# A change to a kernel

A Trainium2 kernel in raw Bass. Each change is traced through the code before it is run; then its result is given, and at the end why.

## The inputs

From the reference program:

~~~python
kernel_name = 'mk_prb_d2_jaxref_r8_6604c0'
~~~

The reference program's inputs, by name, type and shape:

~~~text
L0_attn_x: float32 [16, 512, 128]
L0_attn_W: float32 [128, 128]
L0_attn_k_norm_w: float32 [8]
L0_attn_o_norm_w: float32 [128]
L0_attn_o_norm_b: float32 [128]
L0_attn_eta_raw: float32 [16]
L0_attn_lam_logit: float32 [16]
L0_ffn_w1_w: float32 [512, 128]
L0_ffn_w1_s: float32 [512]
L0_ffn_w2_w: float32 [512, 128]
L0_ffn_w2_s: float32 [512]
L0_ffn_h1_w: float32 [512, 512]
L0_ffn_h1_s: float32 [512]
L0_ffn_h2_w: float32 [512, 512]
L0_ffn_h2_s: float32 [512]
L0_ffn_w3_w: float32 [128, 512]
L0_ffn_w3_s: float32 [128]
L1_attn_Wq: float32 [128, 128]
L1_attn_bq: float32 [128]
L1_attn_Wk: float32 [128, 128]
L1_attn_bk: float32 [128]
L1_attn_Wv: float32 [128, 128]
L1_attn_bv: float32 [128]
L1_attn_Wo: float32 [128, 128]
L1_attn_bo: float32 [128]
L1_attn_gamma: float32 [16]
L1_ffn_W: float32 [128, 128]
L1_ffn_b: float32 [128]
L1_ffn_V_r: float32 [128, 32]
L1_ffn_C: float32 [128, 32]
~~~

## The kernel

This version passes the check below. Parts that the changes do not touch are left out, as marked.

~~~python
import concourse.bass as bass
from concourse import mybir
from contextlib import ExitStack
F32 = mybir.dt.float32
F32R = mybir.dt.float32r
I32 = mybir.dt.int32
ALU = mybir.AluOpType
ACT = mybir.ActivationFunctionType
AX = mybir.AxisListType
B, L, D = 16, 512, 128
H, DH = 16, 8
HID = 512
P = 128
NT = L // P
NB = HID // P
RANK = 32
ROW = 32
G = B * H // P
BG = B // G
BLK = 4
SEG = 64
BSEG = SEG // BLK
# ... lines 23 to 26 left out
def build(nc, io, out):
    scr = {}
    for name in ("xnT", "P", "K", "R", "fac", "W"):
        scr[name] = nc.dram_tensor("scratch_" + name, [B, P, L], F32).ap()
    scr["xf"] = nc.dram_tensor("scratch_xf", [B, L, D], F32).ap()
# ... lines 32 to 38 left out
def constants(nc, ctx):
    c = Tiles()
    def sb(name, shape, dt=F32):
        return ctx.enter_context(nc.sbuf_tensor(name, shape, dt))
    c.ident = sb("ident", [P, P])
# ... lines 44 to 46 left out
    c.w_hi = sb("w_hi", [P, NW, P], F32R)
    c.w_lo = sb("w_lo", [P, NW, P], F32R)
    c.w3 = sb("w3", [P, NB, P])
    c.ws_t = sb("ws_t", [P, P])
# ... lines 51 to 70 left out
    c.first_p = sb("first_p", [P, G, DH, SEG])
    c.first_k = sb("first_k", [P, G, DH, SEG])
    c.first_r = sb("first_r", [P, DH, G, SEG])
    c.first_x = sb("first_x", [P, L])
    c.first_xt = sb("first_xt", [P, NT, P])
    return c
class Sequence:
    def __init__(self, turn, off):
        self.turn, self.off, self.slot = turn, off, off % 2
    def count(self, each, more):
        if self.turn is None:
            return self.off * each + more
        return self.turn * (2 * each) + (self.off * each + more)
    def stores(self):
        if self.turn is None:
            return 16 * (self.off // 2 + 1)
        return self.turn * 16 + 16 * (self.off // 2 + 1)
    def row(self, more=0):
        return bass.ds(self.count(1, more), 1)
def at(s, stage, *more):
    if s is not None:
        stage(s, *more)
def prepare(nc, io, scr, c):
    ctx = ExitStack()
    NSEG = L // SEG
    PLACES = [P, BLK - 1, NSEG, (BLK - 1) * BSEG]
    SWEEPS = 2 * (BLK - 1)
    with ctx:
        def sb(name, shape, dt=F32):
            return ctx.enter_context(nc.sbuf_tensor("p_" + name, shape, dt))
        def sem(name):
            return ctx.enter_context(nc.semaphore("p_" + name))
# ... lines 103 to 106 left out
        def pb(name):
            return ctx.enter_context(nc.psum_tensor("p_" + name, [P, NT, P], F32))
        tile = [P, NT, P]
        x_in = two("x", tile)
# ... lines 111 to 116 left out
        keys_t = sb("keys", tile)
        xnT, kT = two("xnT", [P, L]), two("kT", [P, L])
        k2 = sb("k2", [P, L])
        fac, kout = two("fac", [P, L]), two("kout", [P, L])
        prod = sb("prod", PLACES)
        coup = two("coup", PLACES)
        rr, pp = two("rr", [P, L]), two("pp", [P, L])
        tmp_p = sb("tmp_p", [P, BLK - 1, NSEG, BSEG])
        ps_x, ps_k, ps_s, ps_f = pb("ps_x"), pb("ps_k"), pb("ps_s"), pb("ps_f")
        ps_n = ctx.enter_context(nc.psum_tensor("p_ps_n", [P, BLK - 1, L], F32))
        ps_t = ctx.enter_context(nc.psum_tensor("p_ps_t", [P, L], F32))
        in_ps = ps_n[:, :, 0:NSEG * (BLK - 1) * BSEG].rearrange("p d (s n) -> p d s n", s=NSEG)
        tmp_r = ps_t[:, 0:(BLK - 1) * NSEG * BSEG].rearrange("p (d s b) -> p d s b", d=BLK - 1, s=NSEG)
        x_ready = two_sems("x_ready")
# ... lines 131 to 134 left out
        x_tr, k_tr, xT_ok, kT_ok = sem("x_tr"), sem("k_tr"), sem("xT_ok"), sem("kT_ok")
        s_mm, r_in = sem("s_mm"), sem("r_in")
        k2_ok, f_mm, fac_ok = sem("k2_ok"), sem("f_mm"), sem("fac_ok")
        prod_ok, n_mm, coup_ok = sem("prod_ok"), sem("n_mm"), sem("coup_ok")
        p_in, kout_ok = sem("p_in"), sem("kout_ok")
        r_step, p_step = sem("r_step"), sem("p_step")
        st_x, st_f, st_k, st_r, st_p = (two_sems("st_x"), two_sems("st_f"), two_sems("st_k"), two_sems("st_r"),
                                        two_sems("st_p"))
        nat12 = sb("nat12", [P, 2, NB, P])
        nath = sb("nath", [P, 2, NB, HID])
        nat3, nat_ws = sb("nat3", [P, HID]), sb("nat_ws", [P, P])
        par, work = sb("par", [P, 3]), sb("work", [P, 16])
        ones, o_bias, o_hi, s3 = sb("ones", [P, P]), sb("o_bias", [P, P]), sb("o_hi", [2 * ROW, P], F32R), sb("s3", [P, P])
        peak, ftmp = sb("peak", [P, 1]), sb("ftmp", [1, 2])
        const_done, pool_chain, vec, zeroed = sem("const"), sem("pool_chain"), sem("vec"), sem("zeroed")
        mat_in = [sem(f"mat_in{i}") for i in range(5)]
        small_in, scales_in, later_in, ws_in = sem("small_in"), sem("scales_in"), sem("later_in"), sem("ws_in")
        ws_tr, ws_ok, exps, factors_ok = sem("ws_tr"), sem("ws_ok"), sem("exps"), sem("factors_ok")
        tr_done, hi_done, lo_done, w3_done = sem("tr"), sem("hi"), sem("lo"), sem("w3")
        peak_done, peak_tr = sem("peak_done"), sem("peak_tr")
        first_in = sem("first_in")
        mats = [(nat12[:, 0, :, :], io["L0_ffn_w1_w"].rearrange("(o p) i -> p o i", p=P)),
                (nat12[:, 1, :, :], io["L0_ffn_w2_w"].rearrange("(o p) i -> p o i", p=P)),
                (nath[:, 0, :, :], io["L0_ffn_h1_w"].rearrange("(o p) i -> p o i", p=P)),
                (nath[:, 1, :, :], io["L0_ffn_h2_w"].rearrange("(o p) i -> p o i", p=P)),
                (nat3[:, :], io["L0_ffn_w3_w"])]
        groups = [[nat12[:, w, j, :] for j in range(NB)] for w in range(2)]
        groups += [[nath[:, w, o, i * P:(i + 1) * P] for o in range(NB)] for w in range(2) for i in range(NB)]
# ... lines 163 to 172 stand in the diff
                  (c.knw[:, :], io["L0_attn_k_norm_w"].unsqueeze(0).to_broadcast([H, DH]))]
        SMALL = 16 * len(small)
        scales = [(dst[:, :], io[name].rearrange("(o p) -> p o", p=P))
                  for dst, name in ((c.s1, "L0_ffn_w1_s"), (c.s2, "L0_ffn_w2_s"), (c.t1, "L0_ffn_h1_s"), (c.t2, "L0_ffn_h2_s"))]
        scales += [(s3[:, :], io["L0_ffn_w3_s"].partition_broadcast(P))]
        scales += [(o_bias[row:row + 1, :], io["L0_attn_o_norm_b"].unsqueeze(0)) for row in (0, ROW)]
        SCALES = 16 * len(scales)
        second_ins = [(c.squares[:, n, :], io[name])
                 for n, name in enumerate(("L1_attn_Wq", "L1_attn_Wk", "L1_attn_Wv", "L1_attn_Wo", "L1_ffn_W"))]
        second_ins += [(c.rank[:, 0, :], io["L1_ffn_V_r"]), (c.rank[:, 1, :], io["L1_ffn_C"])]
        second_ins += [(c.biases[:, n, :], io[name].partition_broadcast(P))
                  for n, name in enumerate(("L1_attn_bq", "L1_attn_bk", "L1_attn_bv", "L1_attn_bo", "L1_ffn_b"))]
        second_ins += [(c.gamma[:, :], io["L1_attn_gamma"].unsqueeze(1).to_broadcast([H, DH])),
                  (c.ow[:, :], io["L0_attn_o_norm_w"].partition_broadcast(P))]
        LATER = 16 * len(second_ins)
# ... lines 188 to 190 left out
            return ap.rearrange("p (s i b) -> p i s b", i=BLK, b=BSEG)
        def later(d):
            return slice(d * BSEG, BLK * BSEG)
        def earlier(d):
            return slice(0, (BLK - d) * BSEG)
        def sweep(eng, n, ap, couplings, tmp, step, j):
            rest = BLK - 1 - j
            if j > 0:
                eng.wait_ge(step, n.count(SWEEPS, 2 * SWEEPS + 2 * j))
            eng.tensor_tensor(tmp[:, 0:rest, :, :], couplings[:, 0:rest, :, j * BSEG:(j + 1) * BSEG],
                              by_place(ap)[:, j:j + 1, :, :].to_broadcast([P, rest, NSEG, BSEG]), ALU.mult).then_inc(step, 1)
# ... lines 202 to 210 stand in the diff
                def load(s):
                    if s.off >= 2:
# ... lines 213 to 265 stand in the diff
            def _(pool):
                def per_place(factors):
                    return factors[:, :].unsqueeze(1).unsqueeze(3).to_broadcast([P, NSEG, BLK, BSEG])
                def scaled(n):
# ... lines 270 to 293 stand in the diff
                pool.memset(c.eps_ln[:, :], LN_EPS)
                pool.memset(c.eps_rms[:, :], F32_EPS).then_inc(pool_chain, 1)
                pool.wait_ge(pool_chain, 4)
                pool.affine_select(out=c.ident[:, :], in_=c.ident[:, :], compare_op=ALU.not_equal, fill=1.0,
# ... lines 298 to 301 left out
                pool.affine_select(out=heads, in_=heads, compare_op=ALU.is_ge, fill=0.0,
                                   base=0, pattern=[[-DH, H], [0, DH]], channel_multiplier=1).then_inc(pool_chain, 1)
                pool.wait_ge(const_done, 1)
                pool.tensor_copy(c.by_place[:, :].rearrange("p (s i b) -> p s i b", i=BLK, b=BSEG),
                                 c.ident[:, :].rearrange("p (s b i) -> p s i b", i=BLK, b=BSEG)).then_inc(const_done, 1)
                pool.wait_ge(pool_chain, 5)
                pool.affine_select(out=heads, in_=heads, compare_op=ALU.is_ge, fill=0.0,
                                   base=DH - 1, pattern=[[DH, H], [0, DH]], channel_multiplier=-1).then_inc(const_done, 1)
# ... lines 310 to 319 stand in the diff
                    act.wait_ge(stat_ok, l.count(1, 1))
                    act.activation(std[:, :], mv[:, :, 1], ACT.Sqrt, bias=c.eps_ln[:, :]).then_inc(std_ok, 1)
                def norm(l):
                    act.wait_ge(nm_ok, l.count(1, 1))
                    act.wait_ge(x_tr, l.count(1, 1))
                    for t in range(NT):
                        ins = act.activation(xn[l.slot][:, t, :], x_in[l.slot][:, t, :], ACT.Identity,
                                             scale=rstd[:, t:t + 1], bias=nm[:, t:t + 1])
                    ins.then_inc(xn_ok, 1)
                def square(l):
                    act.wait_ge(ssq_ok, l.count(1, 1))
                    act.wait_ge(xn_ok, l.count(1, 1))
                    act.activation(sq[:, :, :], xn[l.slot][:, :, :], ACT.Square).then_inc(sq_ok, 1)
                def root_mean(m):
# ... lines 334 to 340 stand in the diff
                    act.wait_ge(prod_ok, m.count(1, 1))
                    act.wait_ge(kout_ok, m.count(1, 1))
                    act.wait_ge(p_in, m.count(1, 1))
                    act.wait_ge(k_tr, m.count(1, 2))
# ... lines 345 to 351 stand in the diff
                    act.wait_ge(kT_ok, n.count(1, 2))
                    act.activation(k2[:, :], kT[n.slot][:, :], ACT.Square).then_inc(k2_ok, 1)
                def couplings(n):
                    act.wait_ge(p_step, n.count(SWEEPS, SWEEPS))
                    act.wait_ge(n_mm, n.count(1, 2))
                    for d in range(1, BLK):
# ... lines 358 to 410 stand in the diff
                    dve.wait_ge(x_ready[l.slot], l.stores())
                    for t in range(NT):
                        ins = dve.bn_stats(stats[:, t, :], x_in[l.slot][:, t, :])
                    ins.then_inc(stat, 1)
                def aggregate(l):
                    dve.wait_ge(stat, l.count(1, 1))
                    dve.sem_inc(aggregating, 1)
# ... lines 418 to 420 left out
                def scale(l):
                    dve.wait_ge(std_ok, l.count(1, 1))
                    dve.reciprocal(rstd[:, :], std[:, :]).then_inc(rstd_ok, 1)
                def offset(l):
# ... lines 425 to 427 left out
                def square_sums(m):
# ... lines 429 to 432 left out
                def inverse_rms(m):
                    dve.wait_ge(rms_ok, m.count(1, 2))
                    dve.reciprocal(rrms[:, :], rms[:, :]).then_inc(rrms_ok, 1)
                def keys(m):
                    dve.wait_ge(k_tr, m.count(1, 1))
                    dve.wait_ge(rrms_ok, m.count(1, 1))
                    dve.tensor_tensor(keys_t[:, :, :].rearrange("p t (h k) -> p (t h) k", h=H),
                                      xn[m.slot][:, :, :].rearrange("p t (h k) -> p (t h) k", h=H),
                                      rrms[:, :].unsqueeze(2).to_broadcast([P, NT * H, DH]), ALU.mult).then_inc(keys_ok, 1)
                def products(n):
                    dve.wait_ge(n_mm, n.count(1, 1))
                    dve.wait_ge(kT_ok, n.count(1, 2))
                    raw = by_seg(ps_k[:, :, :].rearrange("p a b -> p (a b)"))
                    k = by_seg(kT[n.slot][:, :])
                    for d in range(1, BLK):
                        ins = dve.scalar_tensor_tensor(out=prod[:, d - 1, :, earlier(d)], in0=raw[:, :, later(d)],
                                                       scalar=c.cfac[:, d - 1:d], in1=k[:, :, earlier(d)],
                                                       op0=ALU.mult, op1=ALU.mult)
# ... lines 451 to 483 stand in the diff
                    chain[0] += 1
                    ins.then_inc(vec, 1)
                    dve.wait_ge(vec, chain[0])
                def head_factors():
                    dve.wait_ge(exps, 1)
                    dve.wait_ge(small_in, SMALL)
                    link(dve.tensor_scalar_add(work[:, 5:6], work[:, 0:1], 1.0))
                    link(dve.tensor_scalar_add(work[:, 6:7], work[:, 2:3], 1.0))
                    link(dve.reciprocal(work[:, 3:4], work[:, 5:6]))
                    link(dve.reciprocal(work[:, 4:5], work[:, 6:7]))
                    link(dve.tensor_scalar(work[:, 7:8], work[:, 3:4], -1.0, 1.0, ALU.mult, ALU.add))
                    link(dve.tensor_tensor(work[:, 8:9], work[:, 7:8], work[:, 1:2], ALU.mult))
                    link(dve.tensor_scalar(c.gate[:, :], work[:, 8:9], 1.0 / DH, None, ALU.mult))
                    link(dve.memset(c.kfac[:, 3:4], 1.0))
                    link(dve.tensor_scalar(c.pfac[:, 0:1], c.gate[:, :], work[:, 3:4], None, ALU.mult))
                    for i in range(1, BLK):
                        link(dve.tensor_scalar(c.pfac[:, i:i + 1], c.pfac[:, i - 1:i], work[:, 3:4], None, ALU.mult))
                        link(dve.tensor_scalar(c.kfac[:, 3 - i:4 - i], c.kfac[:, 4 - i:5 - i], work[:, 3:4], None, ALU.mult))
                    link(dve.tensor_scalar(c.cfac[:, :], c.pfac[:, 0:BLK - 1], c.knw[:, :], None, ALU.mult))
                    link(dve.tensor_tensor(work[:, 9:10], work[:, 4:5], work[:, 4:5], ALU.mult))
                    dve.tensor_tensor(c.lam4[:, :], work[:, 9:10], work[:, 9:10], ALU.mult).then_inc(factors_ok, 1)
                def over_tiles(rows):
                    return rows.unsqueeze(1).to_broadcast([rows.shape[0], NT, P])
                def added_row():
                    dve.wait_ge(scales_in, SCALES)
                    dve.tensor_copy(c.one_rows[:, :], ones[:, :])
                    link(dve.tensor_copy(o_hi[:, :], o_bias[0:2 * ROW, :]))
                    dve.tensor_copy(c.ob_rows[0:ROW, :, :], over_tiles(o_hi[0:ROW, :].bitcast(F32)))
                    dve.tensor_tensor(c.ob_rows[ROW:2 * ROW, :, :], over_tiles(o_bias[ROW:2 * ROW, :]),
                                      over_tiles(o_hi[ROW:2 * ROW, :].bitcast(F32)), ALU.subtract)
                    dve.tensor_copy(c.ob_rows[2 * ROW:P, :, :], over_tiles(o_bias[2 * ROW:P, :]))
                def whether_lower():
# ... lines 516 to 540 stand in the diff
            def _(pe):
                def normed(m):
                    pe.wait_ge(xn_ok, m.count(1, 1))
                    pe.wait_ge(xT_ok, m.count(1, 1))
                    for t in range(NT):
                        ins = nc.tensor.transpose(ps_x[:, t, :], xn[m.slot][:, t, :], c.ident[:, :])
                    ins.then_inc(x_tr, 1)
                def keys(m):
                    pe.wait_ge(keys_ok, m.count(1, 1))
                    pe.wait_ge(kT_ok, m.count(1, 1))
# ... lines 551 to 554 left out
                def static(m):
                    pe.wait_ge(xT_ok, m.count(1, 2))
                    pe.wait_ge(r_in, m.count(1, 1))
                    pe.wait_ge(ws_ok, 1)
# ... lines 559 to 565 stand in the diff
                    for d in range(1, BLK):
                        ins = nc.tensor.matmul(in_ps[:, d - 1, :, earlier(d)], c.head_ones[:, :], prod[:, d - 1, :, earlier(d)],
                                               start=True, stop=True)
# ... lines 569 to 610 stand in the diff
    def __init__(self, off, turn=None, per=1):
        self.off, self.turn, self.per = off, turn, per
    def count(self, each, more=0):
        if self.turn is None:
            return self.off * each + more
        return self.turn * (self.per * each) + (self.off * each + more)
    def back(self, n):
        return Slot(self.off - n, self.turn, self.per)
    def row(self):
        return bass.ds(self.count(1), 1)
def recur_and_feed_forward(nc, io, scr, c):
    ctx = ExitStack()
    SLOTS = B
    NSEG = L // SEG
# ... lines 625 to 632 left out
    with ctx:
        def sb(name, shape, dt=F32):
            return ctx.enter_context(nc.sbuf_tensor(name, shape, dt))
        def sem(name):
            return ctx.enter_context(nc.semaphore(name))
        def bank(name, shape):
            return ctx.enter_context(nc.psum_tensor(name, shape, F32))
# ... lines 640 to 670 left out
        p_laid, k_laid, r_laid, w_saved, first_k = sem("r_p_laid"), sem("r_k_laid"), sem("r_laid"), sem("r_w_saved"), sem("r_first_k")
        m1_ok, w_ok, m2_ok, gain_ok, s_ok = sem("r_m1_ok"), sem("r_w_ok"), sem("r_m2_ok"), sem("r_gain_ok"), sem("r_s_ok")
        x_in, xt_in = sem("f_x_in"), sem("f_xt_in")
# ... lines 674 to 679 left out
        def after_load(eng, seg):
            if seg > 0:
                eng.wait_ge(seg_in[seg % 2], 48 * G * ((seg + 1) // 2))
        def over_groups(name):
            return scr[name].rearrange("(g b) (h k) t -> (b h) g k t", g=G, h=H)
        with nc.Block() as block:
            @block.sync
            def _(sp):
                def load(seg, u):
                    for g in range(G):
                        sp.dma_start(seg_p[u][:, g, :, :], over_groups("P")[:, g, :, bass.ds(seg * SEG, SEG)]).then_inc(seg_in[u], 16)
                        sp.dma_start(seg_k[u][:, g, :, :], over_groups("K")[:, g, :, bass.ds(seg * SEG, SEG)]).then_inc(seg_in[u], 16)
                        sp.dma_start(seg_r[u][:, :, g, :], over_groups("R")[:, g, :, bass.ds(seg * SEG, SEG)]).then_inc(seg_in[u], 16)
# ... lines 693 to 695 left out
                def store(seg, u):
                    sp.wait_ge(w_saved, seg * SEGPH + (SEGPH + 1))
                    for g in range(G):
                        sp.dma_start(over_groups("W")[:, g, :, bass.ds(seg * SEG, SEG)], seg_w[u][:, :, g, :]).then_inc(w_out[u], 16)
                def load_x(s):
                    sp.dma_start(x_f[:, :], scr["xnT"][s.row(), :, :].rearrange("b p t -> p (b t)")).then_inc(x_in, 16)
# ... lines 702 to 704 left out
                def load_xt(q):
                    sp.dma_start(x_t[:, :, :], io["L0_attn_x"][q.row(), :, :].rearrange("b (t p) d -> p (b t) d", p=P)).then_inc(xt_in, 16)
                def store_y(q, more=True):
# ... lines 708 to 710 left out
                    sp.dma_start(scr["xf"][q.row(), :, :].rearrange("b (t p) d -> p (b t) d", p=P), y_t[:, :, :]).then_inc(y_out, 16)
# ... lines 712 to 730 left out
            def _(dve):
                def by_head(ap):
                    return ap.rearrange("p (v g k) -> p v g k", v=DH, g=G).unsqueeze(3).to_broadcast([P, DH, G, BLK, DH])
# ... lines 734 to 738 left out
                dve.tensor_copy(blk_k[0][:, 0, :, :, :], seg_k[0][:, 0, :, :].rearrange("p k (i b) -> p b k i", i=BLK)).then_inc(first_k, 1)
                dve.wait_ge(first_k, 1)
                with dve.Fori(0, NSEG // 2) as it:
                    for u in range(2):
                        dve.wait_ge(p_laid, it * 2 + (u + 1))
                        dve.wait_ge(k_laid, it * 2 + (u + 1))
                        for b in range(BSEG):
# ... lines 746 to 752 left out
                            dve.tensor_tensor(pg[q][:, at, :, :, 0:DH].rearrange("p (v g) i k -> p v g i k", g=G),
                                              by_head(state[q]), of_tokens(tok_p[u], t), ALU.mult).then_inc(m1_ok, 1)
# ... lines 755 to 770 left out
            def _(pool):
                def rest(full, upper, lower, done):
                    pool.tensor_tensor(lower, full, upper.bitcast(F32), ALU.subtract).then_inc(done, 1)
# ... lines 774 to 819 left out
            def _(act):
                def lay_r(phase):
# ... lines 822 to 827 left out
                    act.activation(pg[q][:, :, :, :, DH].rearrange("p a vg i -> p vg a i"),
                                   seg_r[u][:, :, :, :].rearrange("p v g (i b) -> p (v g) b i", i=BLK)[:, :, at * PH:at * PH + PH, :],
                                   ACT.Copy).then_inc(r_laid, 1)
                def save_w(phase):
# ... lines 832 to 836 left out
                    act.activation(seg_w[u][:, :, :, at * TPH:at * TPH + TPH].rearrange("p v g t -> p (v g) t"),
                                   w_of[q], ACT.Copy).then_inc(w_saved, 1)
                def lay_first_k():
                    act.activation(blk_k[0][:, 1, :, :, :], seg_k[0][:, 1, :, :].rearrange("p k (i b) -> p b k i", i=BLK), ACT.Copy).then_inc(k_laid, 1)
# ... lines 841 to 847 left out
                def input_upper(s):
                    act.wait_ge(x_in, s.count(16, 16))
                    if s.turn is not None or s.off > 0:
                        act.wait_ge(z2_mm, s.count(NB))
                    act.activation(x_h[:, :], x_f[:, :], ACT.Copy).then_inc(xh_ok, 1)
                def silu(s, j):
                    act.wait_ge(z1_mm, s.count(NB, j + 1))
                    act.activation(a_f[:, j, :], z1_at[j][:, :], ACT.Silu, scale=c.s1[:, j:j + 1]).then_inc(a_ok, 1)
                def factor(s, j):
                    act.wait_ge(z2_mm, s.count(NB, j + 1))
                    act.activation(b_f[:, j, :], z2_at[j][:, :], ACT.Copy, scale=c.s2[:, j:j + 1]).then_inc(b_ok, 1)
                def gate_upper(s, j):
# ... lines 860 to 862 left out
                    act.activation(g_h[:, j, :], g_f[:, j, :], ACT.Copy).then_inc(gh_ok, 1)
                def hidden(s, o):
                    act.wait_ge(h1_mm, s.count(NB, NB + o + 1))
                    act.activation(h_f[:, o, :], h1_at[o][:, :], ACT.Gelu, scale=c.t1[:, o:o + 1])
                    act.activation(h_h[:, o, :], h1_at[o][:, :], ACT.Gelu, scale=c.t1[:, o:o + 1]).then_inc(hh_ok, 1)
                def last_hidden(q, o):
                    act.wait_ge(h2_mm, q.count(NB, o + 1))
                    act.activation(e_f[:, o, :], h2_at[o][:, :], ACT.Gelu, scale=c.t2[:, o:o + 1]).then_inc(e_ok, 1)
                def result(q):
                    act.wait_ge(y_mm, q.count(1, 1))
                    act.wait_ge(y_out, q.count(16, 16))
                    act.activation(y_t[:, :, :].rearrange("p t d -> p (t d)"), y_at[:, :], ACT.Copy).then_inc(y_ok, 1)
                def batch(n):
                    s = Slot(n)
                    first, second, last = n == 0, n == 1, n == SLOTS - 1
# ... lines 878 to 901 left out
                act.sem_inc(a_ok, NB)
                act.sem_inc(b_ok, NB)
                act.sem_inc(hh_ok, NB)
                act.sem_inc(e_ok, 2 * NB)
                act.sem_inc(y_ok, 2)
                act.sem_inc(y_out, 16)
                act.sem_inc(w_saved, 1)
                for u in range(2):
                    act.sem_inc(w_out[u], 16 * G)
                act.sem_inc(x_in, 16)
                act.sem_inc(xt_in, 16)
# ... lines 913 to 932 left out
            def _(pe):
                general = pe.value_load(c.flag[0:1, 0:1], min_val=0, max_val=1)
                parts = lambda t: [t[:, k, :] for k in range(NB)]
                def product(bank, weights, upper, lower, done, ready=None):
# ... lines 937 to 947 left out
                    nc.tensor.matmul(bank, c.w_hi[:, weights[n - 1], :], lower[n - 1], start=False, stop=True).then_inc(done, 1)
# ... lines 949 to 983 left out
                def first(s, o):
# ... lines 985 to 1011 left out
                last = Slot(SLOTS - 1)
# ... lines 1013 to 1020 left out
def second_layer(nc, io, scr, c, out):
    ctx = ExitStack()
    HW = DH * DH * H // 2
    HEADS = H // 2
    INS = 3
    X1S = 5
    XTS = 4
    with ctx:
        def sb(name, shape):
            return ctx.enter_context(nc.sbuf_tensor("l1_" + name, shape, F32))
        def pb(name):
            return ctx.enter_context(nc.psum_tensor("l1_" + name, [P, NT, P], F32))
        def sem(name):
            return ctx.enter_context(nc.semaphore("l1_" + name))
# ... lines 1035 to 1046 left out
        xn, xnT = several(2, "xn", tile), several(XTS, "xnT", tile)
# ... lines 1048 to 1053 left out
        ps_s = ctx.enter_context(nc.psum_tensor("l1_ps_s", [P, 2, HW], F32))
# ... lines 1055 to 1071 left out
        def at(b, stage, *more):
            if 0 <= b < B:
                stage(b, *more)
        def reuse(eng, done, count):
            if count > 0:
                eng.wait_ge(done, count)
        with nc.Block() as block:
            @block.sync
            def _(sp):
                def load(l):
                    reuse(sp, y_ok, l - INS + 1)
                    reuse(sp, x1_ok, l - INS + 1)
                    u = l % INS
                    sp.dma_start(w_in[u][:, :], scr["W"][l, :, :]).then_inc(in_ok[u], 16)
                    sp.dma_start(fac_in[u][:, :], scr["fac"][l, :, :]).then_inc(in_ok[u], 16)
                    sp.dma_start(xf_in[u][:, :, :], scr["xf"][l, :, :].rearrange("(t p) d -> p t d", p=P)).then_inc(in_ok[u], 16)
                def store(f):
                    sp.wait_ge(res_ok, f + 1)
                    sp.dma_start(out[f, :, :].rearrange("(t p) d -> p t d", p=P), res[f % 2][:, :, :]).then_inc(stored[f % 2], 16)
# ... lines 1091 to 1096 left out
            def _(pool):
# ... lines 1098 to 1115 left out
                def outer(n, t):
# ... lines 1117 to 1120 left out
                    dst = kv[t % 2][:, :, :].rearrange("p a (h v k) -> p (a h) v k", h=HEADS, k=DH)
# ... lines 1122 to 1135 left out
            def _(act):
# ... lines 1137 to 1156 left out
                def normed(m):
# ... lines 1158 to 1197 left out
            def _(dve):
                def statistics(l, src, stats, mv, stat, done):
# ... lines 1200 to 1207 left out
                def factors(l, mv, sd, rs, nm, rs_ok, nm_ok):
# ... lines 1209 to 1276 left out
            def _(pe):
# ... lines 1278 to 1283 left out
                def normed(m):
# ... lines 1285 to 1369 left out
def kernel(**inputs):
# ... lines 1371 to 1375 left out
    arrays, io = {}, {}
    for name in _INS:
        a = _np.ascontiguousarray(inputs[name])
        arrays[f"in_{name}_dram"] = a
        io[name] = nc.dram_tensor(f"in_{name}_dram", a.shape, _mybir.dt.from_np(a.dtype), kind="ExternalInput").ap()
# ... lines 1381 to 1384 left out
~~~

## The check

Each version is built for the chip and then run in the instruction-level simulator with its race detector on. The run must end, and the outputs must be finite and agree with the reference within bounds. A version can fail by a data race, a semaphore race, a deadlock, NaN or inf, wrong values, a read of memory that it has not written, or a refusal by the build. The simulator fills memory that was never written with NaN and refuses most reads of bytes that still belong to an earlier tile.

## Change 1, to the kernel above

~~~diff
--- before.py
+++ after.py
@@ -163,10 +163,7 @@
         groups += [[nat3[:, i * P:(i + 1) * P] for i in range(NB)]]
         of_mat = [0, 1] + [2] * NB + [3] * NB + [4]
         NG = len(groups)
-        EARLY = 6
-        free = [ps_f[:, :, :]] + [ps_n[:, d, :].rearrange("p (n k) -> p n k", n=NB) for d in range(BLK - 1)]
-        def bank_of(g):
-            return free[g % len(free)] if g < EARLY else free[0]
+        MATS_AT = {2: 2, 4: 3, 6: 4}
         small = [(par[:, n:n + 1], io[name].unsqueeze(1).to_broadcast([H, DH]))
                  for n, name in enumerate(("L0_attn_lam_logit", "L0_attn_eta_raw"))]
         small += [(par[:, 2:3], io["L0_attn_lam_logit"].unsqueeze(0).to_broadcast([BG, H])),
@@ -202,9 +199,13 @@
             eng.wait_ge(step, n.count(SWEEPS, 2 * SWEEPS + 2 * j + 1))
             after = by_place(ap)[:, j + 1:BLK, :, :]
             eng.tensor_tensor(after, after, tmp[:, 0:rest, :, :], ALU.add).then_inc(step, 1)
-        def walk(first, last, step):
-            for k in range(first, last):
-                step(*[Sequence(None, k + d) if 0 <= k + d < B else None for d in range(3)])
+        def of(n):
+            return Sequence(None, n) if 0 <= n < B else None
+        def both(n):
+            return 32 * (n.off // 2)
+        def reuse(eng, done, count):
+            if count > 0:
+                eng.wait_ge(done, count)
         with nc.allow_non_contiguous_dma(reason='a few hundred words of scales and per-head factors'), nc.Block() as block:
             @block.sync
             def _(sp):
@@ -213,53 +214,62 @@
                         sp.wait_ge(xn_ok, s.count(1, -1))
                     sp.dma_start(x_in[s.slot][:, :, :], io["L0_attn_x"][s.off, :, :].rearrange("(t p) d -> p t d", p=P)
                                  ).then_inc(x_ready[s.slot], 16)
-                def store(n):
-                    def put(name, tile, done):
-                        sp.dma_start(scr[name][n.off, :, :], tile[n.slot][:, :]).then_inc(done[n.slot], 16)
+                def store(name, n, tile, done):
+                    sp.dma_start(scr[name][n.off, :, :], tile[n.slot][:, :]).then_inc(done[n.slot], 16)
+                def first_rows(n):
+                    return slice(n.off % BG * H, n.off % BG * H + H)
+                def first_segment(tile, n):
+                    return tile[n.slot][:, 0:SEG]
+                def store_normed(n):
                     sp.wait_ge(xT_ok, n.count(1, 2))
-                    put("xnT", xnT, st_x)
+                    store("xnT", n, xnT, st_x)
+                def store_factors(n):
+                    sp.wait_ge(fac_ok, n.count(1, 2))
+                    store("fac", n, fac, st_f)
+                def store_keys(n):
                     sp.wait_ge(kout_ok, n.count(1, 3))
-                    put("K", kout, st_k)
-                    sp.wait_ge(fac_ok, n.count(1, 2))
-                    put("fac", fac, st_f)
+                    sp.dma_start(c.first_k[first_rows(n), n.off // BG, :, :], first_segment(kout, n)).then_inc(st_k[n.slot], 16)
+                    store("K", n, kout, st_k)
+                def store_r(n):
                     sp.wait_ge(r_step, n.count(SWEEPS, 3 * SWEEPS))
-                    put("R", rr, st_r)
+                    sp.dma_start(c.first_r[first_rows(n), :, n.off // BG, :], first_segment(rr, n)).then_inc(st_r[n.slot], 16)
+                    store("R", n, rr, st_r)
+                def store_p(n):
                     sp.wait_ge(p_step, n.count(SWEEPS, 3 * SWEEPS))
-                    put("P", pp, st_p)
-                def first_segment(n):
-                    g, rows = n.off // BG, slice(n.off % BG * H, n.off % BG * H + H)
-                    def by_head(name):
-                        return scr[name][n.off, :, :].rearrange("(h k) t -> h k t", h=H)[:, :, 0:SEG]
-                    sp.wait_ge(st_k[n.slot], n.stores() + 16)
-                    sp.dma_start(c.first_k[rows, g, :, :], by_head("K")).then_inc(first_in, 16)
-                    sp.wait_ge(st_r[n.slot], n.stores() + 16)
-                    sp.dma_start(c.first_r[rows, :, g, :], by_head("R")).then_inc(first_in, 16)
-                    sp.wait_ge(st_p[n.slot], n.stores() + 16)
-                    sp.dma_start(c.first_p[rows, g, :, :], by_head("P")).then_inc(first_in, 16)
-                load(Sequence(None, 0))
-                sp.dma_start(nat_ws[:, :], io["L0_attn_W"]).then_inc(ws_in, 16)
+                    sp.dma_start(c.first_p[first_rows(n), n.off // BG, :, :], first_segment(pp, n)).then_inc(st_p[n.slot], 16)
+                    store("P", n, pp, st_p)
                 for dst, src in small:
                     sp.dma_start(dst, src).then_inc(small_in, 16)
-                load(Sequence(None, 1))
+                sp.dma_start(nat_ws[:, :], io["L0_attn_W"]).then_inc(ws_in, 16)
+                sp.dma_start(*mats[0]).then_inc(mat_in[0], 16)
+                sp.dma_start(*mats[1]).then_inc(mat_in[1], 16)
                 sp.wait_ge(zeroed, 1)
                 for dst, src in scales:
                     sp.dma_start(dst, src).then_inc(scales_in, 16)
-                load(Sequence(None, 2))
-                for off in range(B):
-                    if off + 3 < B:
-                        load(Sequence(None, off + 3))
-                    store(Sequence(None, off))
-                    if off > 0:
-                        first_segment(Sequence(None, off - 1))
-                    for dst, src in second_ins[2 * off:2 * off + 2]:
-                        sp.dma_start(dst, src).then_inc(later_in, 16)
-                sp.dma_start(c.first_x[:, :], scr["xnT"][0, :, :]).then_inc(first_in, 16)
-                sp.dma_start(c.first_xt[:, :, :], io["L0_attn_x"][0, :, :].rearrange("(t p) d -> p t d", p=P)).then_inc(first_in, 16)
-                first_segment(Sequence(None, B - 1))
-                for done in (st_x, st_k, st_f, st_r, st_p):
-                    for u in range(2):
-                        sp.wait_ge(done[u], 16 * (B // 2) + 16)
-                sp.wait_ge(first_in, 48 * B + 32)
+                for k in range(1, B + 4):
+                    at(of(k - 4), store_p)
+                    at(of(k - 3), store_factors)
+                    at(of(k - 2), store_normed)
+                    at(of(k - 3), store_r)
+                    at(of(k - 2), store_keys)
+                    if k > 1:
+                        at(of(k), load)
+                    if k in MATS_AT:
+                        sp.dma_start(*mats[MATS_AT[k]]).then_inc(mat_in[MATS_AT[k]], 16)
+                    if k > 3:
+                        for dst, src in second_ins[2 * (k - 4):2 * (k - 3)]:
+                            sp.dma_start(dst, src).then_inc(later_in, 16)
+                    if k == 8:
+                        sp.wait_ge(st_x[0], 16)
+                        sp.dma_start(c.first_x[:, :], scr["xnT"][0, :, :]).then_inc(first_in, 16)
+                        sp.dma_start(c.first_xt[:, :, :], io["L0_attn_x"][0, :, :].rearrange("(t p) d -> p t d", p=P)).then_inc(first_in, 16)
+                for u in range(2):
+                    sp.wait_ge(st_x[u], 16 * (B // 2))
+                    sp.wait_ge(st_f[u], 16 * (B // 2))
+                    sp.wait_ge(st_k[u], 32 * (B // 2))
+                    sp.wait_ge(st_r[u], 32 * (B // 2))
+                    sp.wait_ge(st_p[u], 32 * (B // 2))
+                sp.wait_ge(first_in, 32)
                 sp.wait_ge(scales_in, SCALES)
                 sp.wait_ge(later_in, LATER)
             @block.gpsimd
@@ -270,24 +280,22 @@
                     pool.wait_ge(kT_ok, n.count(1, 2))
                     pool.wait_ge(small_in, SMALL)
                     pool.wait_ge(factors_ok, 1)
-                    pool.wait_ge(st_p[n.slot], n.stores())
+                    reuse(pool, st_p[n.slot], both(n))
                     pool.tensor_tensor(pp[n.slot][:, :].rearrange("p (s i b) -> p s i b", i=BLK, b=BSEG),
                                        kT[n.slot][:, :].rearrange("p (s i b) -> p s i b", i=BLK, b=BSEG),
                                        per_place(c.pfac), ALU.mult).then_inc(p_in, 1)
                 def outgoing(n):
-                    pool.wait_ge(st_k[n.slot], n.stores())
+                    pool.wait_ge(kT_ok, n.count(1, 2))
+                    pool.wait_ge(factors_ok, 1)
+                    reuse(pool, st_k[n.slot], both(n))
                     pool.tensor_tensor(kout[n.slot][:, :].rearrange("p (s i b) -> p s i b", i=BLK, b=BSEG),
                                        kT[n.slot][:, :].rearrange("p (s i b) -> p s i b", i=BLK, b=BSEG),
                                        per_place(c.kfac), ALU.mult).then_inc(kout_ok, 1)
-                def solve(n):
-                    pool.wait_ge(coup_ok, n.count(1, 2))
-                    pool.wait_ge(p_in, n.count(1, 3))
-                    for j in range(BLK - 1):
-                        sweep(pool, n, pp[n.slot][:, :], coup[n.slot], tmp_p, p_step, j)
-                def step(n, m, l):
-                    at(n, scaled)
-                    at(n, outgoing)
-                    at(n, solve)
+                def solve(n, j):
+                    if j == 0:
+                        pool.wait_ge(coup_ok, n.count(1, 2))
+                        pool.wait_ge(p_in, n.count(1, 3))
+                    sweep(pool, n, pp[n.slot][:, :], coup[n.slot], tmp_p, p_step, j)
                 pool.memset(c.ident[:, :], 0.0).then_inc(pool_chain, 1)
                 pool.memset(c.head_ones[:, :], 1.0).then_inc(pool_chain, 1)
                 pool.memset(c.tri[:, :], 1.0).then_inc(pool_chain, 1)
@@ -310,10 +318,12 @@
                 pool.sem_inc(p_in, 2)
                 pool.sem_inc(kout_ok, 2)
                 pool.sem_inc(p_step, 2 * SWEEPS)
-                for u in range(2):
-                    pool.sem_inc(st_p[u], 16)
-                    pool.sem_inc(st_k[u], 16)
-                walk(-2, B, step)
+                for k in range(2, B + 4):
+                    at(of(k - 3), solve, 1)
+                    at(of(k - 2), outgoing)
+                    at(of(k - 2), scaled)
+                    at(of(k - 3), solve, 2)
+                    at(of(k - 2), solve, 0)
             @block.scalar
             def _(act):
                 def root(l):
@@ -334,7 +344,7 @@
                     act.wait_ge(ssq_ok, m.count(1, 2))
                     act.activation(rms[:, :], ssq[:, :], ACT.Sqrt, bias=c.eps_rms[:, :], scale=1.0 / DH).then_inc(rms_ok, 1)
                 def normed(m):
-                    act.wait_ge(st_x[m.slot], m.stores())
+                    reuse(act, st_x[m.slot], 16 * (m.off // 2))
                     act.wait_ge(x_tr, m.count(1, 3))
                     act.activation(xnT[m.slot][:, :], ps_x[:, :, :].rearrange("p a b -> p (a b)"), ACT.Copy).then_inc(xT_ok, 1)
                 def keys(m):
@@ -345,7 +355,7 @@
                     act.wait_ge(small_in, SMALL)
                     act.activation(kT[m.slot][:, :], ps_k[:, :, :].rearrange("p a b -> p (a b)"), ACT.Copy, scale=c.knw[:, :]).then_inc(kT_ok, 1)
                 def static(m):
-                    act.wait_ge(st_r[m.slot], m.stores())
+                    reuse(act, st_r[m.slot], both(m))
                     act.wait_ge(s_mm, m.count(1, 1))
                     act.activation(rr[m.slot][:, :], ps_s[:, :, :].rearrange("p a b -> p (a b)"), ACT.Copy).then_inc(r_in, 1)
                 def key_squares(n):
@@ -358,53 +368,46 @@
                         ins = act.activation(coup[n.slot][:, d - 1, :, earlier(d)], in_ps[:, d - 1, :, earlier(d)], ACT.Copy)
                     ins.then_inc(coup_ok, 1)
                 def factors(n):
-                    act.wait_ge(st_f[n.slot], n.stores())
+                    reuse(act, st_f[n.slot], 16 * (n.off // 2))
                     act.wait_ge(f_mm, n.count(1, 1))
                     act.wait_ge(factors_ok, 1)
                     act.activation(fac[n.slot][:, :], ps_f[:, :, :].rearrange("p a b -> p (a b)"), ACT.Identity,
                                    scale=c.gate[:, :], bias=1.0).then_inc(fac_ok, 1)
-                def step(n, m, l):
-                    at(n, key_squares)
-                    at(m, normed)
-                    at(m, root_mean)
-                    at(l, root)
-                    at(n, couplings)
-                    at(n, factors)
-                    at(l, norm)
-                    at(m, keys)
-                    at(l, square)
-                    at(m, static)
-                for i in range(len(mats)):
-                    act.dma_start(*mats[i]).then_inc(mat_in[i], 16)
+                def upper(g):
+                    act.wait_ge(tr_done, g + 1)
+                    act.activation(c.w_hi[:, NB * g:NB * g + NB, :], ps_f[:, :, :], ACT.Copy).then_inc(hi_done, 1)
+                def exponentials():
+                    act.wait_ge(small_in, SMALL)
+                    act.activation(work[:, 0:1], par[:, 0:1], ACT.Exp, scale=-1.0)
+                    act.activation(work[:, 1:2], par[:, 1:2], ACT.Tanh)
+                    act.activation(work[:, 2:3], par[:, 2:3], ACT.Exp, scale=-1.0).then_inc(exps, 1)
+                def static_weights():
+                    act.wait_ge(ws_tr, 1)
+                    act.activation(c.ws_t[:, :], ps_t[:, 0:P], ACT.Copy).then_inc(ws_ok, 1)
+                for u in range(2):
+                    act.dma_start(x_in[u][:, :, :], io["L0_attn_x"][u, :, :].rearrange("(t p) d -> p t d", p=P)).then_inc(x_ready[u], 16)
                 act.sem_inc(xT_ok, 1)
                 act.sem_inc(kT_ok, 1)
                 act.sem_inc(r_in, 1)
                 act.sem_inc(coup_ok, 1)
                 act.sem_inc(fac_ok, 1)
-                for u in range(2):
-                    act.sem_inc(st_x[u], 16)
-                    act.sem_inc(st_f[u], 16)
-                    act.sem_inc(st_r[u], 16)
-                def upper(g):
-                    act.wait_ge(tr_done, g + 1)
-                    act.activation(c.w_hi[:, NB * g:NB * g + NB, :], bank_of(g), ACT.Copy).then_inc(hi_done, 1)
-                act.wait_ge(small_in, SMALL)
-                act.activation(work[:, 0:1], par[:, 0:1], ACT.Exp, scale=-1.0)
-                act.activation(work[:, 1:2], par[:, 1:2], ACT.Tanh)
-                act.activation(work[:, 2:3], par[:, 2:3], ACT.Exp, scale=-1.0).then_inc(exps, 1)
+                exponentials()
                 act.wait_ge(const_done, 1)
-                walk(-2, -1, step)
-                act.wait_ge(ws_tr, 1)
-                act.activation(c.ws_t[:, :], ps_t[:, 0:P], ACT.Copy).then_inc(ws_ok, 1)
-                upper(0)
-                upper(1)
-                walk(-1, 0, step)
-                for g in range(2, EARLY):
-                    upper(g)
-                for k in range(B):
-                    walk(k, k + 1, step)
-                    if EARLY + k < NG - 1:
-                        upper(EARLY + k)
+                for k in range(1, B + 3):
+                    at(of(k - 3), key_squares)
+                    at(of(k - 1), root)
+                    at(of(k - 2), root_mean)
+                    at(of(k - 3), couplings)
+                    at(of(k - 3), factors)
+                    at(of(k - 2), normed)
+                    if k == 2:
+                        static_weights()
+                    if 0 <= k - 2 < NG - 1:
+                        upper(k - 2)
+                    at(of(k - 2), keys)
+                    at(of(k - 1), norm)
+                    at(of(k - 1), square)
+                    at(of(k - 2), static)
             @block.vector
             def _(dve):
                 def statistics(l):
@@ -451,33 +454,21 @@
                     ins.then_inc(prod_ok, 1)
                 def solve(n, j):
                     if j == 0:
-                        dve.wait_ge(coup_ok, n.count(1, 2))
+                        dve.wait_ge(n_mm, n.count(1, 2))
                         dve.wait_ge(r_in, n.count(1, 2))
                     sweep(dve, n, rr[n.slot][:, :], in_ps, tmp_r, r_step, j)
-                def step(n, m, l):
-                    at(n, products)
-                    at(m, square_sums)
-                    at(l, statistics)
-                    at(l, aggregate)
-                    at(m, inverse_rms)
-                    at(l, scale)
-                    at(l, offset)
-                    at(m, keys)
-                    at(n, solve, 0)
-                    at(n, solve, 1)
-                    at(n, solve, 2)
                 dve.sem_inc(rms_ok, 1)
                 dve.sem_inc(ssq_ok, 1)
                 dve.sem_inc(prod_ok, 2)
                 dve.sem_inc(r_step, 2 * SWEEPS)
                 def lower(g):
                     dve.wait_ge(hi_done, g + 1)
-                    dve.tensor_tensor(c.w_lo[:, NB * g:NB * g + NB, :], bank_of(g), c.w_hi[:, NB * g:NB * g + NB, :].bitcast(F32),
+                    dve.tensor_tensor(c.w_lo[:, NB * g:NB * g + NB, :], ps_f[:, :, :], c.w_hi[:, NB * g:NB * g + NB, :].bitcast(F32),
                                       ALU.subtract).then_inc(lo_done, 1)
                 def last_weight():
                     dve.wait_ge(tr_done, NG)
                     dve.wait_ge(scales_in, SCALES)
-                    dve.tensor_tensor(c.w3[:, :, :], bank_of(NG - 1), s3[:, :].unsqueeze(1).to_broadcast([P, NB, P]),
+                    dve.tensor_tensor(c.w3[:, :, :], ps_f[:, :, :], s3[:, :].unsqueeze(1).to_broadcast([P, NB, P]),
                                       ALU.mult).then_inc(w3_done, 1)
                 chain = [0]
                 def link(ins):
@@ -516,25 +507,30 @@
                     dve.wait_ge(lo_done, NG - 1)
                     dve.tensor_reduce(peak[:, :], c.w_lo[:, :, :].bitcast(F32), AX.XY, ALU.max,
                                       apply_absolute_value=True).then_inc(peak_done, 1)
-                    added_row()
                     dve.wait_ge(peak_tr, 1)
                     link(dve.tensor_reduce(ftmp[:, 0:1], ps_x[0:1, 0, :], AX.X, ALU.max))
                     link(dve.tensor_scalar(ftmp[:, 1:2], ftmp[:, 0:1], 0.0, None, ALU.is_gt))
                     dve.tensor_copy(c.flag[:, :], ftmp[:, 1:2])
                 link(dve.memset(ones[:, :], 1.0))
                 dve.memset(o_bias[:, :], 0.0).then_inc(zeroed, 1)
-                walk(-2, -1, step)
-                head_factors()
-                lower(0)
-                lower(1)
-                walk(-1, 0, step)
-                for g in range(2, EARLY):
-                    lower(g)
-                for k in range(B):
-                    walk(k, k + 1, step)
-                    if EARLY + k < NG - 1:
-                        lower(EARLY + k)
-                    elif EARLY + k == NG - 1:
+                for k in range(B + 2):
+                    at(of(k - 2), products)
+                    at(of(k), statistics)
+                    at(of(k), aggregate)
+                    at(of(k - 1), square_sums)
+                    at(of(k - 2), solve, 0)
+                    at(of(k - 1), inverse_rms)
+                    at(of(k - 1), keys)
+                    at(of(k - 2), solve, 1)
+                    at(of(k), scale)
+                    at(of(k), offset)
+                    at(of(k - 2), solve, 2)
+                    if k == 1:
+                        head_factors()
+                        added_row()
+                    if 0 <= k - 1 < NG - 1:
+                        lower(k - 1)
+                    elif k - 1 == NG - 1:
                         last_weight()
                 whether_lower()
             @block.tensor
@@ -559,7 +555,6 @@
                     nc.tensor.matmul(ps_s[:, :, :].rearrange("p a b -> p (a b)"), c.ws_t[:, :],
                                      xnT[m.slot][:, :].rearrange("p (s b i) -> p s i b", i=BLK, b=BSEG), start=True, stop=True).then_inc(s_mm, 1)
                 def couplings(n):
-                    pe.wait_ge(lo_done, EARLY)
                     pe.wait_ge(prod_ok, n.count(1, 3))
                     pe.wait_ge(coup_ok, n.count(1, 1))
                     pe.wait_ge(r_step, n.count(SWEEPS, 2 * SWEEPS))
@@ -569,42 +564,32 @@
                     ins.then_inc(n_mm, 1)
                 def factors(n):
                     pe.wait_ge(k2_ok, n.count(1, 1))
-                    pe.wait_ge(lo_done, min(EARLY + n.off, NG - 1))
-                    if n.off >= NG - EARLY:
+                    pe.wait_ge(lo_done, min(n.off + 1, NG - 1))
+                    if n.off >= NG - 1:
                         pe.wait_ge(w3_done, 1)
                     pe.wait_ge(fac_ok, n.count(1, 1))
                     nc.tensor.matmul(ps_f[:, :, :].rearrange("p a b -> p (a b)"), c.head_ones[:, :],
                                      k2[:, :].rearrange("p (s i b) -> p s b i", i=BLK, b=BSEG), start=True, stop=True).then_inc(f_mm, 1)
-                def step(n, m, l):
-                    at(m, normed)
-                    at(n, couplings)
-                    at(n, factors)
-                    at(m, keys)
-                    at(m, static)
                 pe.sem_inc(x_tr, 2)
                 pe.sem_inc(k_tr, 1)
                 pe.sem_inc(n_mm, 1)
                 def weights(g):
                     pe.wait_ge(mat_in[of_mat[g]], 16)
-                    if len(free) <= g < EARLY:
-                        pe.wait_ge(lo_done, g - len(free) + 1)
-                    if g >= EARLY:
-                        pe.wait_ge(fac_ok, g - EARLY + 2)
+                    reuse(pe, fac_ok, g + 1 if g > 0 else 0)
                     for n, square in enumerate(groups[g]):
-                        ins = nc.tensor.transpose(bank_of(g)[:, n, :], square, c.ident[:, :])
+                        ins = nc.tensor.transpose(ps_f[:, n, :], square, c.ident[:, :])
                     ins.then_inc(tr_done, 1)
                 pe.wait_ge(const_done, 4)
                 pe.wait_ge(ws_in, 16)
                 nc.tensor.transpose(ps_t[:, 0:P], nat_ws[:, :], c.ident[:, :]).then_inc(ws_tr, 1)
-                weights(0)
-                weights(1)
-                walk(-1, 0, step)
-                for g in range(2, EARLY):
-                    weights(g)
-                for k in range(B):
-                    walk(k, k + 1, step)
-                    if EARLY + k < NG:
-                        weights(EARLY + k)
+                for k in range(2, B + 3):
+                    at(of(k - 3), couplings)
+                    at(of(k - 2), normed)
+                    at(of(k - 3), factors)
+                    if 0 <= k - 2 < NG:
+                        weights(k - 2)
+                    at(of(k - 2), keys)
+                    at(of(k - 2), static)
                 pe.wait_ge(peak_done, 1)
                 nc.tensor.transpose(ps_x[0:1, 0, :], peak[:, :], c.ident[:, :]).then_inc(peak_tr, 1)
 class Slot:
~~~

### Trace

1. The hunks in order.
 - Lines 163: `EARLY`, `free`, `bank_of` go; `MATS_AT` arrives. Weight groups no longer use `ps_n`, only `ps_f`.
 - Lines 202: `walk` goes; `of`, `both` (32 per earlier same-slot sequence) and `reuse` arrive.
 - SP: `store` is split by tensor. `first_p/k/r` are filled from `pp/kout/rr` in SBUF, sharing `st_p/st_k/st_r`. `mats` move to SP, and `x_in` loads 0 and 1 move to ACT.
 - Pool: `reuse` waits, the initial `st_*` increments removed, `solve` split by j and interleaved.
 - ACT: `reuse` waits, a new loop order, `upper` always on `ps_f`.
 - DVE: `solve` waits on `n_mm` instead of `coup_ok`; a new loop; `added_row` moved to k=1.
 - PE: `lo_done` wait removed from `couplings`; new counts in `factors` and `weights`; a new loop.

2. Weight bank `ps_f`. `len(groups)` is 2+8+1 = 11.
 - `weights(0)` at PE k=2 waits on nothing for the bank. `upper(0)` waits `tr_done` 1, `lower(0)` waits `hi_done` 1, and `factors(0)` at PE k=3 waits `lo_done` 1.
 - `weights(1)` waits `fac_ok` 2, which is the initial 1 plus ACT `factors(0)`.
 - Middle, g=5: `fac_ok` 6 means `factors(4)` is read out, and that matmul waited `lo_done` 5.
 - Last, g=10: `fac_ok` 11. `factors(10)` then waits `w3_done` 1.
 Every handover of this bank is ordered.

3. Does the removed `pe.wait_ge(lo_done, EARLY)` leave `ps_n` open? It guarded weights in `ps_n`, and no weight goes there now. `ps_t` first holds the `nat_ws` transpose. DVE writes `tmp_r` there only after `r_in` 2, which follows `static_weights` through `ws_ok` on PE. Closed.

4. Store counts. `kout[0]` for n=2: `both` gives 32, both DMAs of n=0. The DMAs of n=2 are not issued before `outgoing(2)` passed that wait, so no mixed increments reach 32. The final waits are 32*8 = 256 on `st_k/st_r/st_p` and 128 on `st_x/st_f`, all reached. At k=8, `st_x[0]` 16: `normed(2)` itself waited for 16 before `store_normed(2)` could issue, so the 16 can only be sequence 0.

5. Loads. ACT loads 0 and 1; SP `load(2)` waits `xn_ok` 1, after `norm(0)`. Last `load(15)` waits 14. `mats[2]` is issued at SP k=2 and used by `weights(2)` at PE k=4; `mats[3]` at 4 for g=6 (k=8); `mats[4]` at 6 for g=10 (k=12). `second_ins` indices start at 0 at k=4 and cover all 14 by k=10. `first_in` gets 32, the value waited for.

6. Deadlock?
 - DVE k=1: `inverse_rms(0)` needs ACT k=2 `root_mean(0)`, behind `root(1)`, whose statistics DVE issued earlier. `lower(0)` needs `upper(0)`, behind `normed(0)`, which needs PE k=2 only.
 - DVE k=2: `statistics(2)` needs `load(2)`, behind `store_keys(0)`, hence `kT(0)` and `factors_ok`. DVE passed both prerequisites at k=1.
 - Middle k=8: SP `load(8)` sits behind `store_r(5)` (DVE k=7) and `store_keys(6)` (Pool k=8, after `solve(5,1)`), both reachable from earlier DVE trips. Pool `scaled(6)` needs `store_p(4)`, issued before `store_keys(6)` on SP.
 - Last: `solve(15,0)` Pool k=17, `solve(15,1)` and `(15,2)` k=18, `store_p(15)` SP k=19.
 No cycle appears.

7. Pool `tmp_p`: the add of `solve(k-3,2)` is directly followed by the mult of `solve(k-2,0)`, a write after a read. Both are on Pool, and each core serves its own partitions in order, so the read goes first. The `coup_ok` and `p_in` waits at j=0 still cover the operands. Whether the detector demands a semaphore here the Trainium skill does not say; it stays a small doubt.

8. New DMAs: destination `c.first_k[rows, g, :, :]` is [16, 8, 64], source `kout[:, 0:SEG]` is [128, 64]. Both have 8192 elements, in (h k) t order, with partition in dim 0 on each side. Whether the builder insists on equal shapes is not shown. The data order matches, and the completion of `kout`, `rr` and `pp` is waited for.

9. DVE `solve(n, 0)`: `dve.wait_ge(n_mm, n.count(1, 2))`. ACT `couplings(n)` has `act.wait_ge(n_mm, n.count(1, 2))` and `p_step` at 6n+6. For n=0 both wait for `n_mm` 2, and `p_step` starts at 12. ACT then copies three patterns from `in_ps`, while DVE `sweep` j=0 reads `couplings[:, 0:rest, ...]` from `in_ps`. Both touch the same three banks and all four quadrants. Does another wait separate them? DVE's `r_in` 2 comes from ACT `static(0)` at ACT k=2, which precedes `couplings(0)` at k=3, so it does not follow ACT's read. ACT waits on no `r_step`. Nothing orders the two reads in either direction. For n=7 the values are `n_mm` 9 for both and `p_step` 48 (Pool's `solve(5)`), the same gap; n=15 likewise.

10. Does read against read matter? The Trainium skill's PSUM page states that any two engines on one bank and quadrant at once collide, ScalarE read with VectorE read included, with wrong data mostly returned. The removed `coup_ok` wait was the one line that placed DVE after ACT's copy. PE's overwrite remains guarded by `coup_ok` n+1 and `r_step` 6n+12, so only this pair is exposed. Both wait for the same `n_mm` release, and nothing keeps the two reads from overlapping on the first sequence.

11. `added_row` at k=1 waits `scales_in`, which SP issues after `zeroed`; `o_hi` is covered by `link`. `c.cfac` is written in `head_factors` at k=1, before `products(0)` at k=2. `k2` reuse: `key_squares(n)` follows ACT `factors(n-1)`, which waited `f_mm`. `ps_k`: PE `keys(k-2)` follows `couplings(k-3)`, which waited `prod_ok`. All closed.

12. Weighing: semaphore arithmetic, queue order and the `ps_f` sharing hold. The fault is the unordered ACT and DVE access to the `in_ps` banks, present for every sequence. The forecast is a PSUM bank conflict reported as a race. The remaining chance of passing rests on the checker tolerating two reads; the shape mismatch in step 8 is a lesser risk of refusal.

Verdict before the run: it fails with a data race (chance of passing: 36 in 100).

### Result

The version failed with a data race.

~~~text
PsumBankConflict: PSUM bank conflict (core 0): Activation READ(p_ps_n) and the earlier DVE READ(p_ps_n) both use PSUM bank 4, partitions 0-31, and nothing orders them: the earlier instruction is DVE instruction #62 and engine Activation is only synchronized with DVE instructions through #61.
Prior Instruction I-1424 : DVE TensorTensor wait:S[p_r_in]>=2 out=[dt.float32@p_ps_t_set:[[512, 128], [1, 384]]] in=[dt.float32@p_ps_n_set:[[1536, 128], [512, 3], [48, 8], [1, 16]], dt.float32@p_rr0_set:[[512, 128], [0, 3], [64, 8], [1, 16]]] op=AluOpType.mult  update:S[p_r_step]++1
Current Instruction I-764 : ACT Activation wait:S[p_n_mm]>=2 out=[dt.float32@p_coup0_set:[[1152, 128], [1, 384]]] in=[dt.float32@p_ps_n_set:[[1536, 128], [1, 384]], 0, 1, 0] func=ActivationFunctionType.Copy 
~~~

## Trying a fix

Step 9 found this: the message's READ pair on `p_ps_n` bank 4 is DVE's first `tmp_r` multiply, released by `p_r_in` 2, against ACT's `coup0` copy, released by `p_n_mm` 2. `dve.wait_ge(n_mm, n.count(1, 2))` must again be the `coup_ok` wait, ordering DVE after ACT's copy.

~~~diff
--- before.py
+++ after.py
@@ -455,5 +455,5 @@
                 def solve(n, j):
                     if j == 0:
-                        dve.wait_ge(n_mm, n.count(1, 2))
+                        dve.wait_ge(coup_ok, n.count(1, 2))
                         dve.wait_ge(r_in, n.count(1, 2))
                     sweep(dve, n, rr[n.slot][:, :], in_ps, tmp_r, r_step, j)
~~~

`coup_ok` starts at 1, so n + 2 means ACT's copies of sequence n are complete; they follow `n_mm`, so the matmuls are covered too. The new risk is a cycle: ACT `couplings(n)` sits behind `root(n + 2)` and `root_mean(n + 1)`, but DVE issues `aggregate` and `square_sums` for them before `solve(n, 0)`. PE's overwrite stays guarded. A second fault hidden in the reordered loops, such as reuse of `tmp_p`, is the remaining risk. Chance of passing: 82 in 100.

The patched version failed with a data race.

~~~text
RaceCondition: Single-core race (core 0)
WRITE(p_tmp_p) without proper synchronization with prior op READ(p_tmp_p) which is Pool instruction #25, but this WRITE is only synchronized with Pool instructions through #24.
Prior Instruction I-382 :  PL TensorTensor wait:S[p_p_step]>=17 out=[dt.float32@p_pp0_set+48:[[512, 128], [64, 8], [1, 16]]] in=[dt.float32@p_pp0_set+48:[[512, 128], [64, 8], [1, 16]], dt.float32@p_tmp_p_set:[[384, 128], [1, 128]]] op=AluOpType.add  update:S[p_p_step]++1
Current Instruction I-385 :  PL TensorTensor wait:S[p_p_in]>=4 out=[dt.float32@p_tmp_p_set:[[384, 128], [1, 384]]] in=[dt.float32@p_coup1_set:[[1152, 128], [48, 24], [1, 16]], dt.float32@p_pp1_set:[[512, 128], [0, 3], [64, 8], [1, 16]]] op=AluOpType.mult  update:S[p_p_step]++1
~~~

### A second try, on top of the first

The first fault is gone; the run now shows another that it hid, which step 7 left as a doubt. The message names the last add of Pool's `solve(0, 2)`, at `p_step` 17, still reading `tmp_p` while the multiply of `solve(1, 0)`, waiting `p_in` 4, overwrites it. Before the change `scaled(1)` ran after that add, so its `p_in` increment also covered the read. The new loop runs `scaled` before `solve(of(k - 3), 2)`, so `p_in` proves only older work, and `sweep` waits on `step` only for j > 0. The repair must wait for every sweep before n: initial 12 plus 6n, 18 for n = 1. DVE's `tmp_r` needs nothing: PE `couplings` waits the same `r_step` count, and `n_mm` and `coup_ok` carry it back.

~~~diff
--- before.py
+++ after.py
@@ -296,4 +296,5 @@
                         pool.wait_ge(coup_ok, n.count(1, 2))
                         pool.wait_ge(p_in, n.count(1, 3))
+                        pool.wait_ge(p_step, n.count(SWEEPS, 2 * SWEEPS))
                     sweep(pool, n, pp[n.slot][:, :], coup[n.slot], tmp_p, p_step, j)
                 pool.memset(c.ident[:, :], 0.0).then_inc(pool_chain, 1)
~~~

For n = 0 the wait is 12, the initial increment; for later n it is 6n + 12, which Pool's own completed sweeps supply before `solve(n, 0)`, so it adds no cycle and cannot count later steps. It orders the last read of `tmp_p` before the overwrite for every sequence. Slot reuse of `pp`, `kout` and `coup` recounts as guarded. What remains is some other fault in unprinted lines or later phases that neither stopped run reached. Chance of passing: 85 in 100.

The patched version passed the check.

The run confirms that both waits together satisfy the check; it was not on a chip. The `coup_ok` wait removes the fault that a chip would meet. The `p_step` wait supplies the order that the check demands on `tmp_p`. Both Pool instructions start at partition 0 and cover 128 partitions, so each core already reads and then overwrites its own partitions in order, as step 7 says; that wait is there for the check. "`sweep` waits on `step` only for j > 0" holds only for the multiply: the add waits at j = 0 too. What is given up is DVE reading `in_ps` beside ACT's copy, and Pool starting `solve(n, 0)` before its last add completes. The split stores and new loops remain.

## Why change 1 failed

Two engines may not access one PSUM bank and quadrant at once, two reads included. The rule comes from the message and from the Trainium skill's PSUM page. Before the change, the `coup_ok` wait in DVE's `solve` kept its reads behind ACT's copy. A chip would be harmed when the reads overlap: that page measured `PSUM_COLLISION` and mostly wrong data for ScalarE read with VectorE read. No chip run of this kernel is shown.

The second report has its own rule: the check wants a wait that covers the completion of Pool's read before a later Pool instruction overwrites the same bytes.

The trace in hindsight. The forecast was right. Step 9 decided it by pairing the two `n_mm` waits and ruling out `r_in` and `p_step`; step 10 supplied the rule that reads collide too. Recounts agree: `n_mm` 9 and `p_step` 48 at n=7, and PE's guards `coup_ok` n+1 and `r_step` 6n+12.

The first result settles step 12's doubt about two reads, and step 8's doubt about refusal, since the program was built and simulated. The second settles step 7's doubt on `tmp_p`: the detector does demand a semaphore there, although each core serves its own partitions in order. The list in step 12 should have carried that doubt. The patched version ran to its end, so no deadlock of the kind step 6 looked for stopped it.

To carry over. When a consumer's wait is moved from a second reader's completion (`coup_ok`) to the producer's (`n_mm`), check whether both readers are different engines on the same PSUM bank and quadrant. Reads by ScalarE and VectorE need an order there too. When calls on one engine are reordered, check also which buffer reuse the old order covered through another call's semaphore, as `p_in` did for `tmp_p`.
